# A change to a kernel

A Trainium2 kernel in raw Bass. Each change is traced through the code before it is run; then its result is given, and at the end why.

## The inputs

From the reference program:

~~~python
kernel_name = 'mk_hybrid_d1_jaxref_r8_847b2b'
~~~

The reference program's inputs, by name, type and shape:

~~~text
L0_attn_a_x: float32 [1, 1024, 256]
L0_attn_a_qkv_w: float32 [768, 256]
L0_attn_a_qkv_norm_w: float32 [256]
L0_attn_a_proj_w: float32 [256, 256]
L0_attn_a_proj_norm_w: float32 [256]
L0_attn_a_norm_w: float32 [256]
L0_attn_a_s: float32 [16]
L0_attn_b_wq: float32 [256, 256]
L0_attn_b_wk: float32 [256, 256]
L0_attn_b_wv: float32 [256, 256]
L0_attn_b_wo: float32 [256, 256]
L0_attn_b_fq1_w: float32 [16, 16]
L0_attn_b_fq1_b: float32 [16]
L0_attn_b_fq2_w: float32 [16, 16]
L0_attn_b_fq2_b: float32 [16]
L0_attn_b_fk1_w: float32 [16, 16]
L0_attn_b_fk1_b: float32 [16]
L0_attn_b_fk2_w: float32 [16, 16]
L0_attn_b_fk2_b: float32 [16]
L0_attn_b_norm_w: float32 [16]
L0_ffn_router_w: float32 [256, 8]
L0_ffn_router_b: float32 [8]
L0_ffn_expert_w: float32 [8, 256, 256]
L0_ffn_expert_b: float32 [8, 256]
L0_ffn_out_w: float32 [256, 256]
L0_ffn_out_b: float32 [256]
~~~

## The kernel

This version passes the check below. Parts that the changes do not touch are left out, as marked.

~~~python
from contextlib import ExitStack
import numpy as np
import concourse.bass as bass
from concourse import mybir
F32 = mybir.dt.float32
F32R = mybir.dt.float32r
U32 = mybir.dt.uint32
ALU = mybir.AluOpType
ACT = mybir.ActivationFunctionType
AX = mybir.AxisListType
P = 128
T = 1024
D = 256
KH = D // P
HEADS = 16
DH = D // HEADS
NT = T // P
E = 8
GROUPS = E * D // 512
SLOTS = HEADS
EPS32 = float(np.finfo(np.float32).eps)
LN_EPS = 1e-5
NORM_EPS = 1e-6
HEAD_EPS = 1e-5
QK_SCALE = DH ** -0.5
C_ID, C_ONE, C_CAUSAL, C_DIFF, C_BLOCK, C_TT, C_PAIR, C_IOTA, C_EVEN, C_ODD, C_SECOND, C_REV, C_END = (
    0, 128, 256, 384, 512, 640, 768, 896, 904, 905, 906, 907, 908)
S_DECAY, S_HNORM, S_ROUTER, S_S, S_END = 0, 2, 3, 19, 35
R_QKVN, R_NORM, R_PROJN, R_B1, R_B2, R_OUTB, R_RB, R_END = (
    0, 256, 512, 768, 1280, 1792, 2048, 2056)
def head_of(j, i):
    return 8 * (i // 2) + 2 * j + i % 2
def build(nc, x, cst, small, rows, wqkv, wproj, bdiag, wq, wk, wv, wo, wexp, bexp, wout, out):
    with ExitStack() as ctx:
        def sb(name, shape, dt=F32):
            return ctx.enter_context(nc.sbuf_tensor(name, shape, dt))
        def sem(name):
            return ctx.enter_context(nc.semaphore(name))
        def psum(name, shape):
            return ctx.enter_context(nc.psum_tensor(name, shape, F32))
        S = psum("S", [P, 4 * 512])
        TA = psum("TA", [P, 512])
        TF = psum("TF", [P, 512])
        EX = psum("EX", [P, 2, 512])
# ... lines 45 to 107 left out
        z2 = sb("z2", [P, D])
        sq = sb("sq", [P, D])
        sq2 = sb("sq2", [P, D])
        sums = sb("sums", [P, 2])
        u1 = sb("u1", [P, 1])
        u2 = sb("u2", [P, HEADS])
        r2 = sb("r2", [P, HEADS])
        r2m = sb("r2m", [P, 1])
# ... lines 116 to 151 left out
        at_st, at_mv, at_u, at_rs, at_h, at_hT, at_hi, at_lo = (
            sem("at_st"), sem("at_mv"), sem("at_u"), sem("at_rs"), sem("at_h"), sem("at_hT"), sem("at_hi"), sem("at_lo"))
        at_proj, at_projv, at_f, at_qk, at_v, at_turned, at_qT, at_kT, at_ql, at_kl = (
            sem("at_proj"), sem("at_projv"), sem("at_f"), sem("at_qk"), sem("at_v"), sem("at_turned"), sem("at_qT"), sem("at_kT"),
            sem("at_ql"), sem("at_kl"))
        at_sc, at_p, at_kv, at_ocopy, at_o, at_state, at_sbd = sem("at_sc"), sem("at_p"), sem("at_kv"), sem("at_ocopy"), sem("at_o"), sem("at_state"), sem("at_sbd")
        at_sq, at_z1, at_u1, at_u2, at_r2, at_z2, at_zT, at_zhi, at_zlo, at_y, at_x = (
            sem("at_sq"), sem("at_z1"), sem("at_u1"), sem("at_u2"), sem("at_r2"), sem("at_z2"), sem("at_zT"),
            sem("at_zhi"), sem("at_zlo"), sem("at_y"), sem("at_x"))
        f_st, f_mv, f_u, f_rs, f_xn, f_xr, f_T, f_hi, f_lo, f_lg = (
# ... lines 162 to 172 left out
        G_STEPS = 8
        def since(eng, s, n):
            if not isinstance(n, int) or n > 0:
                eng.wait_ge(s, n)
        def steps(eng, step, between):
            step(0, "a", None, "a", False, False)
            between()
            step(1, "a", "a", "a", True, False)
            with eng.Fori(2, NT - 1) as n:
                step(n, "a", "a", "a", True, True)
            step(NT - 1, "a", "a", "b", True, True)
            step(NT, "b", "a", "b", True, True)
            with eng.Fori(NT + 1, 2 * NT - 1) as n:
                step(n, "b", "b", "b", True, True)
            step(2 * NT - 1, "b", "b", None, True, True)
            step(2 * NT, None, "b", None, True, True)
            step(2 * NT + 1, None, None, None, False, True)
        block = ctx.enter_context(nc.Block())
        @block.sync
# ... lines 192 to 212 left out
        def _(pool):
# ... lines 214 to 220 left out
            def start(kind, n):
                since(pool, at_v, n)
                since(pool, at_u, n + 1)
                if kind == "a":
                    pool.tensor_tensor(rs_a[:], var_a[:], mhalf[:, 0:1], ALU.pow).then_inc(s_pow, 1)
                    pool.wait_ge(s_pow, n + 1)
                    pool.tensor_tensor(rs_a[:], rs_a[:], wmean[:, 0:1], ALU.mult).then_inc(at_rs, 1)
                else:
                    pool.tensor_tensor(rs_a[:], var_a[:], mhalf[:, 0:1], ALU.pow).then_inc(at_rs, 1)
            def decayed_k(n):
                since(pool, at_qk, 2 * n + 2)
                pool.tensor_tensor(kl[:].rearrange("p (h d) -> p h d", d=DH),
                                   qk[:, D:2 * D].rearrange("p (h d) -> p h d", d=DH),
                                   lam_k[:].unsqueeze(2).to_broadcast([P, HEADS, DH]), ALU.mult).then_inc(at_kl, 1)
            def decayed_q(n):
                since(pool, at_qT, n + 1)
                pool.tensor_tensor(qTl[:], qT[:], lam_q[:], ALU.mult).then_inc(at_ql, 1)
            def products(n):
                since(pool, at_f, n - NT + 1)
                pool.tensor_tensor(qk[:, 0:D], f1[:, 0:D], f2[:, 0:D], ALU.mult).then_inc(at_qk, 1)
            def norms(kind, n):
                if kind == "a":
                    since(pool, at_u2, n + 1)
                    pool.tensor_tensor(r2[:, 0:1], u2[:, 0:1], mhalf[:, 0:1], ALU.pow).then_inc(s_pow2, 1)
                    pool.wait_ge(s_pow2, n + 1)
                    pool.tensor_tensor(r2m[:], r2[:, 0:1], wmean[:, 1:2], ALU.mult).then_inc(at_r2, 1)
                else:
                    since(pool, at_u2, n + 1)
                    pool.tensor_tensor(r2[:], u2[:], mhalf[:], ALU.pow).then_inc(at_r2, 1)
            def own_heads(kind, n):
                since(pool, at_state, n + 1)
                state, sbd = (state_a, sbd_a) if kind == "a" else (state_b, sbd_b)
                pool.tensor_tensor(sbd[:], state[:], c[:, C_BLOCK:C_BLOCK + P].unsqueeze(1).to_broadcast([P, KH, P]),
                                   ALU.mult).then_inc(at_sbd, 1)
            def root_x(n):
                since(pool, f_u, n + 1)
                pool.tensor_tensor(rs_f[:], var_f[:], mhalf[:, 0:1], ALU.pow).then_inc(f_rs, 1)
            def biased_x(u):
                since(pool, f_x, u)
                pool.tensor_tensor(xr[:], xc[:], rw[:, R_OUTB:R_OUTB + D], ALU.add).then_inc(f_xr, 1)
            def step(n, kind, last, front, mix, tail):
                if front:
                    start(front, n + 1)
                if last:
                    root_x(n - 1)
                if kind:
                    own_heads(kind, n)
                if front == "a":
                    decayed_k(n + 1)
                if front == "b":
                    products(n + 1)
                if kind:
                    norms(kind, n)
                if front == "a":
                    decayed_q(n + 1)
                if mix:
                    biased_x(n - 1)
            def between():
                pool.wait_ge(ld_rows, 16)
                pool.wait_ge(s_ehi, 1)
                pool.tensor_tensor(we_lo[:, 1, :], we_f[:, 1, :], we_hi[:, 1, :].bitcast(F32),
                                   ALU.subtract).then_inc(s_elo, 1)
# ... lines 283 to 294 left out
        def _(act):
# ... lines 296 to 310 left out
            def second_ternary():
                act.wait_ge(s_mean, 2)
                act.activation(tern2, wproj_f[:].rearrange("p k n -> p (k n)"), ACT.Copy,
                               scale=wscale[:, 1:2]).then_inc(s_scaled, 1)
            def hi_h(n):
                since(act, at_hT, n + 1)
                act.activation(h_hi[:], S[:, 0:D], ACT.Copy).then_inc(at_hi, 1)
            def hi_x(u):
                since(act, f_T, u + 1)
                act.activation(x_hi[:], TF[:, D:2 * D], ACT.Copy).then_inc(f_hi, 1)
            def evac_qk(kind, n):
                since(act, at_rs, n + 1)
                if kind == "a":
                    since(act, at_proj, n + 1)
                    act.activation(qk[:, 0:D], S[:, 0:D], ACT.Copy, scale=rs_a[:, 0:1]).then_inc(at_qk, 1)
                    act.activation(qk[:, D:2 * D], S[:, D:2 * D], ACT.Copy, scale=rs_a[:, 0:1]).then_inc(at_qk, 1)
            def evac_v(kind, n):
                v0 = 2 * D if kind == "a" else 4 * D
                since(act, at_projv, n + 1)
                act.activation(v[:], S[:, v0:v0 + D], ACT.Copy, scale=rs_a[:, 0:1]).then_inc(at_v, 1)
            def evac_qT(n):
                since(act, at_turned, 2 * n + 1)
                act.activation(qT[:], S[:, 1536:1536 + D].rearrange("p (k t) -> p k t", k=KH), ACT.Copy).then_inc(at_qT, 1)
            def squares(kind, n):
                since(act, at_o, n + 1)
                if kind == "a":
                    act.activation(o_sb[:], TA[:, 0:D], ACT.Copy).then_inc(at_ocopy, 1)
                    since(act, at_ocopy, n + 1)
                    act.activation(sq[:], o_sb[:], ACT.Square, accum_out=sums[:, 0:1]).then_inc(at_sq, 1)
                    since(act, at_z1, n + 1)
                    act.activation(sq2[:], z1[:], ACT.Square, accum_out=sums[:, 1:2]).then_inc(s_sq2, 1)
                else:
                    act.activation(sq[:], TA[:, 0:D], ACT.Square).then_inc(at_sq, 1)
            def hi_z(n):
                since(act, at_zT, n + 1)
                act.activation(z_hi[:], TA[:, 0:D], ACT.Copy).then_inc(at_zhi, 1)
            def tanh(u):
                since(act, f_d, u + 1)
                act.activation(th[:], dl[:], ACT.Tanh, scale=0.5).then_inc(f_th, 1)
            def gelu(u, g):
                since(act, f_ex, GROUPS * u + g + 1)
                act.activation(hb[:, g, :], EX[:, g % 2, :], ACT.Gelu_apprx_tanh).then_inc(f_gelu, 1)
            def hi_a(u):
                since(act, f_aT, u + 1)
                act.activation(a_hi[:], TF[:, 0:D], ACT.Copy).then_inc(f_ahi, 1)
            def step(n, kind, last, front, mix, tail):
                if tail:
                    gelu(n - 2, 2)
                if mix:
                    hi_x(n - 1)
                if front:
                    hi_h(n + 1)
                if tail:
                    gelu(n - 2, 3)
                if front:
                    evac_qk(front, n + 1)
                if mix:
                    tanh(n - 1)
                    gelu(n - 1, 0)
                if tail:
                    hi_a(n - 2)
                if kind:
                    squares(kind, n)
                if front:
                    evac_v(front, n + 1)
                if mix:
                    gelu(n - 1, 1)
                if front:
                    evac_qT(n + 1)
                if kind:
                    hi_z(n)
            def between():
                act.activation(wr_hi[:], sm[:, S_ROUTER:S_ROUTER + KH * E].rearrange("p (k e) -> p k e", k=KH), ACT.Copy)
                act.activation(pair[:], c[:, C_PAIR:C_PAIR + P], ACT.Copy)
                act.wait_ge(ld_be, 16)
                act.wait_ge(s_fill, 1)
                act.activation(be[0:2, :], be_f[:], ACT.Copy).then_inc(s_be, 1)
                act.wait_ge(ld_wout, 16)
                act.activation(wout_hi[:], wout_f[:], ACT.Copy)
                act.wait_ge(ld_b, 16 * 5)
                act.activation(wb_hi[:, :, 4 * D:5 * D], wv_f[:], ACT.Copy)
                act.wait_ge(s_fold, 1)
                act.activation(wb_hi[:, :, 0:4 * D], S[:].rearrange("p (k n) -> p k n", k=KH), ACT.Copy)
                act.wait_ge(s_wos, 1)
                act.activation(wo_hi[:], wo_s[:], ACT.Copy).then_inc(s_bhi, 1)
            act.wait_ge(ld_wproj, 16)
            second_ternary()
            hi_h(0)
            evac_qk("a", 0)
            evac_v("a", 0)
            evac_qT(0)
            act.wait_ge(ld_e, 16)
            act.activation(we_hi[:], we_f[:], ACT.Copy).then_inc(s_ehi, 1)
            steps(act, step, between)
        @block.tensor
        def _(pe):
            pe.wait_ge(ld_c, 16)
            for m in range(2):
                pe.wait_ge(s_abs, m + 1)
                pe.matmul((TA, TF)[m][:, 0:1], c[:, C_ONE:C_ONE + P], absum[:, m:m + 1], start=True, stop=True).then_inc(s_sum, 1)
            def turn_h(n):
                since(pe, at_h, n + 1)
                since(pe, at_p, 2 * n - 1)
                for k in range(KH):
                    last = pe.transpose(S[:, P * k:P * k + P], hn[:, P * k:P * k + P], ident)
                last.then_inc(at_hT, 1)
            def project(kind, n, part):
                if part == "qk":
                    since(pe, at_hi, n + 1)
                    since(pe, at_lo, n + 1)
                w_hi, w_lo, width = (wqkv_t, None, 3 * D) if kind == "a" else (wb_hi, wb_lo, 5 * D)
                passes = [(h_hi, w_hi), (h_lo, w_hi)] + ([(h_hi, w_lo)] if w_lo is not None else [])
                n0, n1, done = (0, width - D, at_proj) if part == "qk" else (width - D, width, at_projv)
                for k in range(KH):
                    for i, (h, w) in enumerate(passes):
                        for c0 in range(n0, n1, 512):
                            c1 = min(c0 + 512, n1)
                            last = pe.matmul(S[:, c0:c1], h[:, P * k:P * k + P], w[:, k, c0:c1],
                                             start=(k == 0 and i == 0), stop=(k == KH - 1 and i == len(passes) - 1))
                last.then_inc(done, 1)
            def turn_qk(n):
                since(pe, at_qk, 2 * n + 2)
                for base, m in ((1536, 0), (0, 1)):
                    for f in range(KH):
                        last = pe.transpose(S[:, base + P * f:base + P * f + P],
                                            qk[:, D * m + P * f:D * m + P * f + P], ident)
                    last.then_inc(at_turned, 1)
            def scores(n, half, u=None):
                if half == 0:
                    since(pe, at_qT, n + 1)
                    since(pe, at_kT, n + 1)
                    since(pe, at_v, n + 1)
                for m in range(8):
                    i, j = m // 2, 2 * half + m % 2
                    rows_j = slice(32 * j, 32 * j + 32)
                    last = pe.matmul(S[:, 512 * j + P * i:512 * j + P * i + P], kT[rows_j, i % 2, i // 2, :],
                                     qT[rows_j, i // 2, :], start=True, stop=True)
                    if m == 7:
                        last.then_inc(at_sc, 1)
                    elif u is not None:
                        expert(u, 2 + half, m)
            def state_products(kind, n):
                since(pe, at_x, n)
                since(pe, at_sbd, n + 1)
                q, sbd = (qT, sbd_b) if kind == "b" else (qTl, sbd_a)
                if kind == "a":
                    since(pe, at_ql, n + 1)
                    since(pe, at_kl, n + 1)
                for f in range(KH):
                    pe.matmul(TA[:, P * f:P * f + P], q[:, f, :], sbd[:, f, :], start=(f == 0), stop=False,
                              skip_group_check=True)
                for f in range(KH):
                    lhs = qk[:, D + P * f:D + P * f + P] if kind == "b" else kl[:, P * f:P * f + P]
                    last = pe.matmul(TA[:, D + P * f:D + P * f + P], lhs, v[:, P * f:P * f + P], start=False, stop=True,
                                     skip_group_check=True)
                last.then_inc(at_kv, 1)
            def heads(n, half, u=None):
                if half == 0:
                    since(pe, at_state, n + 1)
                since(pe, at_p, 2 * n + 1 + half)
                for m in range(8):
                    j, i = 2 * half + m // 4, m % 4
                    h = head_of(j, i)
                    last = pe.matmul(TA[:, DH * h:DH * h + DH], pr[:, 4 * j + i, :], v[:, DH * h:DH * h + DH],
                                     start=False, stop=True, skip_group_check=True)
                    if m < 7 and u is not None:
                        expert(u, half, m)
                if half == 1:
                    last.then_inc(at_o, 1)
            def turn_z(n):
                since(pe, at_z2, n + 1)
                for k in range(KH):
                    last = pe.transpose(TA[:, P * k:P * k + P], z2[:, P * k:P * k + P], ident)
                last.then_inc(at_zT, 1)
            def project_out(kind, n):
                since(pe, at_zhi, n + 1)
                since(pe, at_zlo, n + 1)
                w_hi, w_lo = (wproj_t, None) if kind == "a" else (wo_hi, wo_lo)
                passes = [(z_hi, w_hi), (z_lo, w_hi)] + ([(z_hi, w_lo)] if w_lo is not None else [])
                for k in range(KH):
                    for i, (z, w) in enumerate(passes):
                        last = pe.matmul(TA[:, D:2 * D], z[:, P * k:P * k + P], w[:, k, :],
                                         start=(k == 0 and i == 0), stop=(k == KH - 1 and i == len(passes) - 1))
                last.then_inc(at_y, 1)
            def turn_x(u):
                since(pe, f_xn, u + 1)
                for k in range(KH):
                    last = pe.transpose(TF[:, D + P * k:D + P * k + P], xn[:, P * k:P * k + P], ident)
                last.then_inc(f_T, 1)
            def router(u):
                since(pe, f_hi, u + 1)
                since(pe, f_lo, u + 1)
                for k in range(KH):
                    for i, (h, w) in enumerate(((x_hi, wr_hi), (x_hi, wr_lo), (x_lo, wr_hi))):
                        last = pe.matmul(TF[:, D:D + E], h[:, P * k:P * k + P], w[:, k, :],
                                         start=(k == 0 and i == 0), stop=(k == KH - 1 and i == 2))
                last.then_inc(f_lg, 1)
            def expert(u, g, m):
                cols = slice(512 * g, 512 * g + 512)
                if m == 0:
                    since(pe, f_gelu, GROUPS * u + g - 1)
                    pe.matmul(EX[:, g % 2, :], pair[:], be[:, cols], start=True, stop=False)
                else:
                    k, i = (m - 1) // 3, (m - 1) % 3
                    h, w = ((x_hi, we_hi), (x_hi, we_lo), (x_lo, we_hi))[i]
                    last = pe.matmul(EX[:, g % 2, :], h[:, P * k:P * k + P], w[:, k, cols],
                                     start=False, stop=(m == 6))
                    if m == 6:
                        last.then_inc(f_ex, 1)
            def experts(u, g):
                for m in range(7):
                    expert(u, g, m)
            def turn_a(u, last_tile):
                since(pe, f_acc, E * u + E)
                if not last_tile:
                    since(pe, f_g, G_STEPS * (u + 1) + 1)
                for k in range(KH):
                    last = pe.transpose(TF[:, P * k:P * k + P], acc[:, 1, P * k:P * k + P], ident)
                last.then_inc(f_aT, 1)
            def mix_out(u):
                since(pe, f_ahi, u + 1)
                since(pe, f_alo, u + 1)
                for k in range(KH):
                    for i, (h, w) in enumerate(((a_hi, wout_hi), (a_hi, wout_lo), (a_lo, wout_hi))):
                        last = pe.matmul(TF[:, 0:D], h[:, P * k:P * k + P], w[:, k, :],
                                         start=(k == 0 and i == 0), stop=(k == KH - 1 and i == 2))
                last.then_inc(f_y, 1)
            def step(n, kind, last, front, mix, tail):
                if kind:
                    scores(n, 0, n - 2 if tail else None)
                elif tail:
                    experts(n - 2, 2)
                if last:
                    project_out(last, n - 1)
                if kind:
                    scores(n, 1, n - 2 if tail else None)
                elif tail:
                    experts(n - 2, 3)
                if mix:
                    turn_x(n - 1)
                if front:
                    turn_h(n + 1)
                if kind:
                    state_products(kind, n)
                if front:
                    project(front, n + 1, "qk")
                if mix:
                    router(n - 1)
                if kind:
                    heads(n, 0, n - 1 if mix else None)
                elif mix:
                    experts(n - 1, 0)
                if tail:
                    turn_a(n - 2, not mix)
                if kind:
                    heads(n, 1, n - 1 if mix else None)
                elif mix:
                    experts(n - 1, 1)
                if front:
                    project(front, n + 1, "v")
                if tail:
                    mix_out(n - 2)
                if front:
                    turn_qk(n + 1)
                if kind:
                    turn_z(n)
            def between():
                pe.wait_ge(ld_b, 16 * 5)
                since(pe, at_qT, 2)
                since(pe, at_kT, 2)
                for k in range(KH):
                    for m, w in enumerate((wq_n, wk_n, wq_n, wk_n)):
                        for f in range(KH):
                            last = pe.matmul(S[:, 1024 * k + D * m + P * f:1024 * k + D * m + P * f + P],
                                             w[:, f, P * k:P * k + P], bd[:, m, :], start=True, stop=True)
                last.then_inc(s_fold, 1)
                pe.wait_ge(s_blo, 1)
                pe.wait_ge(s_bhi, 1)
                pe.wait_ge(s_elo, 2)
                pe.wait_ge(s_be, 2)
            pe.wait_ge(s_tern, 1)
            turn_h(0)
            project("a", 0, "qk")
            project("a", 0, "v")
            turn_qk(0)
            pe.wait_ge(s_tern, 2)
            steps(pe, step, between)
        @block.vector
        def _(dve):
            dve.wait_ge(ld_sm, 16)
            dve.tensor_scalar(neg_s[:], sm[:, S_S:S_S + HEADS], -1.0, None, ALU.mult).then_inc(s_neg, 1)
            dve.tensor_scalar(neg_sf[:], sm[:, S_DECAY:S_DECAY + KH], -1.0, None, ALU.mult).then_inc(s_neg, 1)
            def mean_magnitude(m, loaded, w, count):
                dve.wait_ge(loaded, 16)
                dve.tensor_reduce(absum[:, m:m + 1], w[:].rearrange("p k n -> p (k n)"), AX.X, ALU.add,
                                  apply_absolute_value=True).then_inc(s_abs, 1)
                dve.wait_ge(s_sum, m + 1)
                dve.tensor_scalar(wmean[:, m:m + 1], (TA, TF)[m][:, 0:1], 1.0 / count, 1e-5, ALU.mult,
                                  ALU.max).then_inc(s_lt, 1)
                dve.wait_ge(s_lt, 2 * m + 1)
                dve.reciprocal(wscale[:, m:m + 1], wmean[:, m:m + 1]).then_inc(s_mean, 1)
            def ternary(m, src, width, dst):
                dve.wait_ge(s_scaled, m + 1)
                dve.tensor_scalar(tern_lt[:, 0:width], src, -0.5, None, ALU.is_lt).then_inc(s_lt, 1)
                dve.wait_ge(s_lt, 2 * m + 2)
                dve.scalar_tensor_tensor(out=dst, in0=src, scalar=0.5, in1=tern_lt[:, 0:width], op0=ALU.is_gt,
                                         op1=ALU.subtract).then_inc(s_tern, 1)
            def tile_of(kind, n):
                src, slot = (xs, n) if kind == "a" else (xf, n - NT)
                return src[:, slot, :] if isinstance(slot, int) else src[:, bass.ds(slot, 1), :]
            def prep(kind, n):
                xt = tile_of(kind, n)
                dve.bn_stats(st_a[:], xt).then_inc(at_st, 1)
                since(dve, at_st, n + 1)
                dve.sem_inc(passed, 1)
                dve.bn_aggr(mv_a[:], st_a[:]).then_inc(at_mv, 1)
                since(dve, at_mv, n + 1)
                if kind == "a":
                    dve.tensor_scalar(var_a[:], mv_a[:, 1:2], 1.0 + EPS32, LN_EPS * EPS32, ALU.mult,
                                      ALU.add).then_inc(at_u, 1)
                    since(dve, at_hT, n)
                    dve.scalar_tensor_tensor(out=hn[:], in0=xt, scalar=mv_a[:, 0:1], in1=rw[:, R_QKVN:R_QKVN + D],
                                             op0=ALU.subtract, op1=ALU.mult).then_inc(at_h, 1)
                else:
                    dve.tensor_scalar(var_a[:], mv_a[:, 1:2], LN_EPS, None, ALU.add).then_inc(at_u, 1)
                    since(dve, at_hT, n)
                    dve.tensor_scalar(hn[:], xt, mv_a[:, 0:1], None, ALU.subtract).then_inc(at_h, 1)
            def lo_h(n):
                since(dve, at_hi, n + 1)
                dve.tensor_tensor(h_lo[:], S[:, 0:D], h_hi[:].bitcast(F32), ALU.subtract).then_inc(at_lo, 1)
            def features(n):
                since(dve, at_rs, n + 1)
                since(dve, at_proj, n + 1)
                dve.scalar_tensor_tensor(out=f1[:], in0=S[:, 0:512], scalar=rs_a[:, 0:1], in1=rw[:, R_B1:R_B1 + 512],
                                         op0=ALU.mult, op1=ALU.add)
                dve.scalar_tensor_tensor(out=f2[:], in0=S[:, 512:1024], scalar=rs_a[:, 0:1],
                                         in1=rw[:, R_B2:R_B2 + 512], op0=ALU.mult, op1=ALU.add).then_inc(at_f, 1)
                since(dve, at_f, n - NT + 1)
                dve.tensor_tensor(qk[:, D:2 * D], f1[:, D:2 * D], f2[:, D:2 * D], ALU.mult).then_inc(at_qk, 1)
            def even_odd_k(n):
                since(dve, at_turned, 2 * n + 2)
                dve.tensor_tensor(kT[:].rearrange("p e k t -> p e (k t)"),
                                  S[:, 0:D].unsqueeze(1).to_broadcast([P, 2, D]),
                                  c[:, C_EVEN:C_EVEN + 2].unsqueeze(2).to_broadcast([P, 2, D]),
                                  ALU.mult).then_inc(at_kT, 1)
            def mask(kind, n, half):
                if True:
                    since(dve, at_sc, 2 * n + 1 + half)
                    m = (decay[:, 8 * half:8 * half + 8, :] if kind == "a" else
                         causal.unsqueeze(1).to_broadcast([P, 8, P]))
                    dve.tensor_tensor(pr[:, 8 * half:8 * half + 8, :],
                                      S[:, 1024 * half:1024 * half + 1024].rearrange("p (s t) -> p s t", t=P), m,
                                      ALU.mult).then_inc(at_p, 1)
            def outputs(kind, n):
                if kind == "a":
                    since(dve, at_ocopy, n + 1)
                    dve.tensor_tensor(z2[:], o_sb[:], norm2[:], ALU.mult).then_inc(at_z2, 1)
                    dve.tensor_tensor(z1[:], o_sb[:], rw[:, R_NORM:R_NORM + D], ALU.mult).then_inc(at_z1, 1)
                    since(dve, at_sq, n + 1)
                    dve.tensor_scalar(u1[:], sums[:, 0:1], EPS32 / D, EPS32 * NORM_EPS / QK_SCALE ** 2, ALU.mult,
                                      ALU.add).then_inc(at_u1, 1)
                    since(dve, s_sq2, n + 1)
                    since(dve, at_u1, n + 1)
                    dve.scalar_tensor_tensor(out=u2[:, 0:1], in0=sums[:, 1:2], scalar=1.0 / D, in1=u1[:],
                                             op0=ALU.mult, op1=ALU.add).then_inc(at_u2, 1)
                else:
                    since(dve, at_sq, n + 1)
                    dve.tensor_reduce(u2[:], sq[:].rearrange("p (h d) -> p h d", d=DH), AX.X, ALU.add).then_inc(at_u1, 1)
                    since(dve, at_u1, n + 1)
                    dve.tensor_scalar(u2[:], u2[:], 1.0 / DH, HEAD_EPS / QK_SCALE ** 2, ALU.mult,
                                      ALU.add).then_inc(at_u2, 1)
                    since(dve, at_r2, n + 1)
                    dve.tensor_tensor(z2[:].rearrange("p (h d) -> p h d", d=DH),
                                      TA[:, 0:D].rearrange("p (h d) -> p h d", d=DH),
                                      r2[:].unsqueeze(2).to_broadcast([P, HEADS, DH]), ALU.mult).then_inc(at_z2, 1)
            def add_state(kind, n):
                since(dve, at_sbd, n + 1)
                since(dve, at_kv, n + 1)
                if kind == "a":
                    for f in range(KH):
                        last = dve.scalar_tensor_tensor(
                            out=state_a[:, f, :], in0=state_a[:, f, :], scalar=lam_p[:, f:f + 1],
                            in1=TA[:, D + P * f:D + P * f + P], op0=ALU.mult, op1=ALU.add)
                    last.then_inc(at_state, 1)
                else:
                    dve.tensor_tensor(state_b[:], state_b[:], TA[:, D:2 * D].rearrange("p (f t) -> p f t", f=KH),
                                      ALU.add).then_inc(at_state, 1)
            def lo_z(n):
                since(dve, at_zhi, n + 1)
                dve.tensor_tensor(z_lo[:], TA[:, 0:D], z_hi[:].bitcast(F32), ALU.subtract).then_inc(at_zlo, 1)
            def residual_a(kind, n):
                xt = tile_of(kind, n)
                since(dve, f_xr, n)
                since(dve, at_y, n + 1)
                if kind == "a":
                    since(dve, at_r2, n + 1)
                    dve.scalar_tensor_tensor(out=xc[:], in0=TA[:, D:2 * D], scalar=r2m[:, 0:1], in1=xt,
                                             op0=ALU.mult, op1=ALU.add).then_inc(at_x, 1)
                else:
                    dve.tensor_tensor(xc[:], TA[:, D:2 * D], xt, ALU.add).then_inc(at_x, 1)
            def stats_x(u):
                since(dve, at_x, u + 1)
                dve.bn_stats(st_f[:], xc[:]).then_inc(f_st, 1)
                since(dve, f_st, u + 1)
                dve.sem_inc(passed, 1)
                dve.bn_aggr(mv_f[:], st_f[:]).then_inc(f_mv, 1)
                since(dve, f_mv, u + 1)
                dve.tensor_scalar(var_f[:], mv_f[:, 1:2], LN_EPS, None, ALU.add).then_inc(f_u, 1)
            def norm_x(u):
                since(dve, f_T, u)
                since(dve, f_rs, u + 1)
                dve.tensor_scalar(xn[:], xc[:], mv_f[:, 0:1], rs_f[:, 0:1], ALU.subtract, ALU.mult).then_inc(f_xn, 1)
            def lo_x(u):
                since(dve, f_hi, u + 1)
                dve.tensor_tensor(x_lo[:], TF[:, D:2 * D], x_hi[:].bitcast(F32), ALU.subtract).then_inc(f_lo, 1)
            def choose(u):
                since(dve, f_lg, u + 1)
                dve.tensor_tensor(lg[:], TF[:, D:D + E], rw[:, R_RB:R_RB + E], ALU.add).then_inc(f_g, 1)
                since(dve, f_g, G_STEPS * u + 1)
                dve.sem_inc(passed, 1)
# ... lines 731 to 736 left out
                since(dve, f_th, u + 1)
                dve.tensor_scalar(g12[:, 0:1], th[:], 0.5, 0.5, ALU.mult, ALU.add)
                dve.tensor_scalar(g12[:, 1:2], th[:], -0.5, 0.5, ALU.mult, ALU.add).then_inc(f_g, 1)
                since(dve, f_g, G_STEPS * u + 5)
                for i in range(2):
                    dve.tensor_scalar(oh[:, i, :], c[:, C_IOTA:C_IOTA + E], ixf[:, i:i + 1], g12[:, i:i + 1],
                                      ALU.is_equal, ALU.mult).then_inc(f_g, 1)
                since(dve, f_g, G_STEPS * u + 7)
                dve.tensor_tensor(gates[:], oh[:, 0, :], oh[:, 1, :], ALU.add).then_inc(f_g, 1)
                since(dve, f_g, G_STEPS * u + 8)
            def combine(u, g):
                since(dve, f_gelu, GROUPS * u + g + 1)
                for e in (2 * g, 2 * g + 1):
                    h = hb[:, g, D * (e % 2):D * (e % 2) + D]
                    if e == 0:
                        since(dve, f_aT, u)
                        dve.tensor_scalar(acc[:, 0, :], h, gates[:, 0:1], None, ALU.mult).then_inc(f_acc, 1)
                    else:
                        since(dve, f_acc, E * u + e)
                        dve.scalar_tensor_tensor(out=acc[:, e % 2, :], in0=h, scalar=gates[:, e:e + 1],
                                                 in1=acc[:, (e + 1) % 2, :], op0=ALU.mult, op1=ALU.add).then_inc(f_acc, 1)
            def lo_a(u):
                since(dve, f_ahi, u + 1)
                dve.tensor_tensor(a_lo[:], TF[:, 0:D], a_hi[:].bitcast(F32), ALU.subtract).then_inc(f_alo, 1)
            def residual_f(u):
                xt = xf[:, u, :] if isinstance(u, int) else xf[:, bass.ds(u, 1), :]
                since(dve, f_xr, u + 1)
                since(dve, f_y, u + 1)
                dve.tensor_tensor(xt, TF[:, 0:D], xr[:], ALU.add).then_inc(f_x, 1)
            def step(n, kind, last, front, mix, tail):
                if front:
                    prep(front, n + 1)
                if last:
                    residual_a(last, n - 1)
                    stats_x(n - 1)
                if kind:
                    mask(kind, n, 0)
                if last:
                    norm_x(n - 1)
                if tail:
                    combine(n - 2, 2)
                if mix:
                    lo_x(n - 1)
                if front:
                    lo_h(n + 1)
                if kind:
                    add_state(kind, n)
                    mask(kind, n, 1)
                if tail:
                    combine(n - 2, 3)
                if front == "b":
                    features(n + 1)
                if mix:
                    choose(n - 1)
                    combine(n - 1, 0)
                if tail:
                    lo_a(n - 2)
                if kind:
                    outputs(kind, n)
                if mix:
                    combine(n - 1, 1)
                if tail:
                    residual_f(n - 2)
                if front:
                    even_odd_k(n + 1)
                if kind:
                    lo_z(n)
            def between():
                dve.wait_ge(s_ehi, 1)
                dve.tensor_tensor(we_lo[:, 0, :], we_f[:, 0, :], we_hi[:, 0, :].bitcast(F32),
                                  ALU.subtract).then_inc(s_elo, 1)
                dve.wait_ge(ld_b, 16 * 5)
                dve.tensor_scalar(wo_s[:], wo_f[:], sm[:, S_HNORM:S_HNORM + 1], None, ALU.mult).then_inc(s_wos, 1)
                dve.wait_ge(s_be, 1)
                dve.scalar_tensor_tensor(out=be[0:2, :], in0=be[0:2, :].bitcast(F32),
                                         scalar=c[0:2, C_SECOND:C_SECOND + 1], in1=be_f[:], op0=ALU.mult,
                                         op1=ALU.add).then_inc(s_be, 1)
                dve.wait_ge(s_bhi, 1)
                dve.tensor_tensor(wr_lo[:], sm[:, S_ROUTER:S_ROUTER + KH * E].rearrange("p (k e) -> p k e", k=KH),
                                  wr_hi[:].bitcast(F32), ALU.subtract)
                dve.tensor_tensor(wout_lo[:], wout_f[:], wout_hi[:].bitcast(F32), ALU.subtract)
                dve.tensor_tensor(wb_lo[:, :, 4 * D:5 * D], wv_f[:], wb_hi[:, :, 4 * D:5 * D].bitcast(F32),
                                  ALU.subtract)
                dve.tensor_tensor(wb_lo[:, :, 0:4 * D], S[:].rearrange("p (k n) -> p k n", k=KH),
                                  wb_hi[:, :, 0:4 * D].bitcast(F32), ALU.subtract)
                dve.wait_ge(s_wos, 1)
                dve.tensor_tensor(wo_lo[:], wo_s[:], wo_hi[:].bitcast(F32), ALU.subtract).then_inc(s_blo, 1)
                dve.wait_ge(ld_rows, 16)
            mean_magnitude(0, ld_wqkv, wqkv_f, 3 * D * D)
            dve.wait_ge(ld_x0, 16)
# ... lines 827 to 831 left out
            ternary(1, tern2, KH * D, wproj_t[:].rearrange("p k n -> p (k n)"))
            even_odd_k(0)
            dve.wait_ge(s_exp, 1)
            dve.tensor_tensor(decay[:], decay[:], causal.unsqueeze(1).to_broadcast([P, SLOTS, P]),
# ... lines 836 to 840 left out
def halves(a):
    return np.ascontiguousarray(a.reshape(KH, P, -1).transpose(1, 0, 2))
def constants():
    p, t = np.arange(P)[:, None], np.arange(P)[None, :]
    a = np.zeros((P, C_END), np.float32)
    a[:, C_ID:C_ID + P] = p == t
    a[:, C_ONE:C_ONE + P] = 1
    a[:, C_CAUSAL:C_CAUSAL + P] = p <= t
    a[:, C_DIFF:C_DIFF + P] = np.maximum(t - p, 0)
    a[:, C_BLOCK:C_BLOCK + P] = p // DH == t // DH
    a[:, C_TT:C_TT + P] = t
    a[0:2, C_PAIR:C_PAIR + P] = 1
    a[:, C_IOTA:C_IOTA + E] = np.arange(E)
    a[:, C_EVEN:C_EVEN + 1] = p // DH % 2 == 0
    a[:, C_ODD:C_ODD + 1] = p // DH % 2 == 1
    a[1, C_SECOND] = -1
    a[:, C_REV:C_REV + 1] = P - p
    return a
def kernel(**inputs):
# ... lines 860 to 862 left out
    A, B, F = "L0_attn_a_", "L0_attn_b_", "L0_ffn_"
    small = np.zeros((P, S_END), np.float32)
    small[:, S_DECAY:S_DECAY + KH] = np.repeat(a[A + "s"], DH).reshape(KH, P).T
    small[:, S_HNORM] = np.tile(a[B + "norm_w"], P // DH)
    small[:, S_ROUTER:S_S] = halves(a[F + "router_w"]).reshape(P, KH * E)
    small[:, S_S:S_END] = a[A + "s"]
    rows = np.concatenate([
        a[A + "qkv_norm_w"], a[A + "norm_w"], a[A + "proj_norm_w"],
        np.tile(a[B + "fq1_b"], HEADS), np.tile(a[B + "fk1_b"], HEADS),
        np.tile(a[B + "fq2_b"], HEADS), np.tile(a[B + "fk2_b"], HEADS),
        a[F + "out_b"], a[F + "router_b"]])[None, :]
    bdiag = np.zeros((P, 4, P), np.float32)
    for m, name in enumerate(("fq1_w", "fk1_w", "fq2_w", "fk2_w")):
        for h in range(P // DH):
            bdiag[DH * h:DH * h + DH, m, DH * h:DH * h + DH] = a[B + name].T
    experts = a[F + "expert_w"].transpose(1, 0, 2).reshape(D, E * D)
    arrays = {
# ... lines 880 to 885 left out
    arrays = {f"in_{k}": np.ascontiguousarray(w) for k, w in arrays.items()}
    nc = bacc.Bacc("TRN2", target_bir_lowering=False, num_devices=1)
    args = [nc.dram_tensor(k, w.shape, mybir.dt.from_np(w.dtype), kind="ExternalInput").ap() for k, w in arrays.items()]
    args.append(nc.dram_tensor("out_0", (1, T, D), F32, kind="ExternalOutput").ap())
# ... lines 890 to 893 left out
~~~

## The check

Each version is built for the chip and then run in the instruction-level simulator with its race detector on. The run must end, and the outputs must be finite and agree with the reference within bounds. A version can fail by a data race, a semaphore race, a deadlock, NaN or inf, wrong values, a read of memory that it has not written, or a refusal by the build. The simulator fills memory that was never written with NaN and refuses most reads of bytes that still belong to an earlier tile. The race detector takes semaphore waits and drains, with what follows from them, as order. Queue order serves between TensorE's matmuls and transposes, except in the row-tile case below; on another engine it does not order a compute instruction's write after an earlier compute instruction's read, whatever the distance. It also counts as data races, when nothing orders them, two engines on one PSUM bank and 32-partition quadrant, reads included; two matmuls from different row tiles of one tiling mode into one bank and quadrant; and two Pool instructions in which different Q7 cores both read or both write the same 16 partitions, the cores being counted from each operand's start partition. A wait on an engine's compute instruction covers its earlier compute instructions. Most reads of SBUF or PSUM bytes last written under another tensor's name are refused, padding included.

## Change 1, to the kernel above

~~~diff
--- before.py
+++ after.py
@@ -337,10 +337,11 @@
                     act.activation(o_sb[:], TA[:, 0:D], ACT.Copy).then_inc(at_ocopy, 1)
                     since(act, at_ocopy, n + 1)
                     act.activation(sq[:], o_sb[:], ACT.Square, accum_out=sums[:, 0:1]).then_inc(at_sq, 1)
+                else:
+                    act.activation(sq[:], TA[:, 0:D], ACT.Square).then_inc(at_sq, 1)
+            def squares_z(n):
                     since(act, at_z1, n + 1)
                     act.activation(sq2[:], z1[:], ACT.Square, accum_out=sums[:, 1:2]).then_inc(s_sq2, 1)
-                else:
-                    act.activation(sq[:], TA[:, 0:D], ACT.Square).then_inc(at_sq, 1)
             def hi_z(n):
                 since(act, at_zT, n + 1)
                 act.activation(z_hi[:], TA[:, 0:D], ACT.Copy).then_inc(at_zhi, 1)
@@ -354,6 +355,8 @@
                 since(act, f_aT, u + 1)
                 act.activation(a_hi[:], TF[:, 0:D], ACT.Copy).then_inc(f_ahi, 1)
             def step(n, kind, last, front, mix, tail):
+                if last:
+                    hi_z(n - 1)
                 if tail:
                     gelu(n - 2, 2)
                 if mix:
@@ -372,13 +375,12 @@
                 if kind:
                     squares(kind, n)
                 if front:
+                    evac_qT(n + 1)
                     evac_v(front, n + 1)
+                if kind == "a":
+                    squares_z(n)
                 if mix:
                     gelu(n - 1, 1)
-                if front:
-                    evac_qT(n + 1)
-                if kind:
-                    hi_z(n)
             def between():
                 act.activation(wr_hi[:], sm[:, S_ROUTER:S_ROUTER + KH * E].rearrange("p (k e) -> p k e", k=KH), ACT.Copy)
                 act.activation(pair[:], c[:, C_PAIR:C_PAIR + P], ACT.Copy)
@@ -435,7 +437,7 @@
                         last = pe.transpose(S[:, base + P * f:base + P * f + P],
                                             qk[:, D * m + P * f:D * m + P * f + P], ident)
                     last.then_inc(at_turned, 1)
-            def scores(n, half, u=None):
+            def scores(n, half, u=None, last_z=False):
                 if half == 0:
                     since(pe, at_qT, n + 1)
                     since(pe, at_kT, n + 1)
@@ -449,6 +451,8 @@
                         last.then_inc(at_sc, 1)
                     elif u is not None:
                         expert(u, 2 + half, m)
+                    if m == 3 and last_z:
+                        turn_z(n - 1)
             def state_products(kind, n):
                 since(pe, at_x, n)
                 since(pe, at_sbd, n + 1)
@@ -537,8 +541,10 @@
                 last.then_inc(f_y, 1)
             def step(n, kind, last, front, mix, tail):
                 if kind:
-                    scores(n, 0, n - 2 if tail else None)
+                    scores(n, 0, n - 2 if tail else None, last is not None)
                 elif tail:
+                    if last:
+                        turn_z(n - 1)
                     experts(n - 2, 2)
                 if last:
                     project_out(last, n - 1)
@@ -567,13 +573,10 @@
                 elif mix:
                     experts(n - 1, 1)
                 if front:
+                    turn_qk(n + 1)
                     project(front, n + 1, "v")
                 if tail:
                     mix_out(n - 2)
-                if front:
-                    turn_qk(n + 1)
-                if kind:
-                    turn_z(n)
             def between():
                 pe.wait_ge(ld_b, 16 * 5)
                 since(pe, at_qT, 2)
@@ -666,6 +669,14 @@
                     since(dve, at_ocopy, n + 1)
                     dve.tensor_tensor(z2[:], o_sb[:], norm2[:], ALU.mult).then_inc(at_z2, 1)
                     dve.tensor_tensor(z1[:], o_sb[:], rw[:, R_NORM:R_NORM + D], ALU.mult).then_inc(at_z1, 1)
+                else:
+                    since(dve, at_sq, n + 1)
+                    dve.tensor_reduce(u2[:], sq[:].rearrange("p (h d) -> p h d", d=DH), AX.X, ALU.add).then_inc(at_u1, 1)
+                    since(dve, at_u1, n + 1)
+                    dve.tensor_scalar(u2[:], u2[:], 1.0 / DH, HEAD_EPS / QK_SCALE ** 2, ALU.mult,
+                                      ALU.add).then_inc(at_u2, 1)
+            def output_scales(kind, n):
+                if kind == "a":
                     since(dve, at_sq, n + 1)
                     dve.tensor_scalar(u1[:], sums[:, 0:1], EPS32 / D, EPS32 * NORM_EPS / QK_SCALE ** 2, ALU.mult,
                                       ALU.add).then_inc(at_u1, 1)
@@ -674,11 +685,6 @@
                     dve.scalar_tensor_tensor(out=u2[:, 0:1], in0=sums[:, 1:2], scalar=1.0 / D, in1=u1[:],
                                              op0=ALU.mult, op1=ALU.add).then_inc(at_u2, 1)
                 else:
-                    since(dve, at_sq, n + 1)
-                    dve.tensor_reduce(u2[:], sq[:].rearrange("p (h d) -> p h d", d=DH), AX.X, ALU.add).then_inc(at_u1, 1)
-                    since(dve, at_u1, n + 1)
-                    dve.tensor_scalar(u2[:], u2[:], 1.0 / DH, HEAD_EPS / QK_SCALE ** 2, ALU.mult,
-                                      ALU.add).then_inc(at_u2, 1)
                     since(dve, at_r2, n + 1)
                     dve.tensor_tensor(z2[:].rearrange("p (h d) -> p h d", d=DH),
                                       TA[:, 0:D].rearrange("p (h d) -> p h d", d=DH),
@@ -767,6 +773,7 @@
                 if front:
                     prep(front, n + 1)
                 if last:
+                    lo_z(n - 1)
                     residual_a(last, n - 1)
                     stats_x(n - 1)
                 if kind:
@@ -793,14 +800,14 @@
                     lo_a(n - 2)
                 if kind:
                     outputs(kind, n)
+                if front:
+                    even_odd_k(n + 1)
+                if kind:
+                    output_scales(kind, n)
                 if mix:
                     combine(n - 1, 1)
                 if tail:
                     residual_f(n - 2)
-                if front:
-                    even_odd_k(n + 1)
-                if kind:
-                    lo_z(n)
             def between():
                 dve.wait_ge(s_ehi, 1)
                 dve.tensor_tensor(we_lo[:, 0, :], we_f[:, 0, :], we_hi[:, 0, :].bitcast(F32),
~~~

### Trace

Step 1. Hunks in the diff's order.
- ACT `squares`: the sum of squares of `z1` moves into `squares_z(n)` (`sq2`, `sums[:, 1:2]`, `at_z1`, `s_sq2`).
- ACT `step`: `hi_z(n - 1)` opens the next step. `evac_qT(n + 1)` now precedes `evac_v(front, n + 1)`, and `squares_z(n)` follows for kind "a".
- PE `scores`: gains `last_z`; `turn_z(n - 1)` is issued after m == 3 (TA, `at_zT`).
- PE `step`: passes the flag. At step 16 `turn_z(15)` precedes `experts(14, 2)`. `turn_qk(n + 1)` now precedes `project(front, n + 1, "v")`, and the closing `turn_z(n)` goes.
- DVE `outputs`: splits into `outputs` and `output_scales` (`u1`, `u2`, `sums`, `z2`, `at_u1`, `at_u2`, `at_z2`).
- DVE `step`: `lo_z(n - 1)` comes before `residual_a`, and `even_odd_k(n + 1)` sits between `outputs` and `output_scales`.

Step 2. Does delaying `squares_z` endanger `z1` or `sums`? In step n, DVE writes `z1` and increments `at_z1`; ACT waits for n + 1. DVE rewrites `z1` one step later, after its own `since(dve, s_sq2, n + 1)` in `output_scales(n)`. ACT rewrites `sums[:, 0:1]` in `squares(n+1)` after `at_o` n + 2. That follows PE `heads`, which waited for `at_state` n + 2, a DVE instruction later than `output_scales(n)`. The Trainium skill's PSUM page puts completion increments on the producing instruction, and the check lets a wait on a compute instruction cover its engine's earlier compute instructions. This closes.

Step 3. Can the ACT, PE and DVE openings of a step deadlock? Take n = 1: ACT waits for `at_zT` >= 1. PE reaches `turn_z(0)` inside `scores(1, 0)`, which needs `at_qT`, `at_kT` and `at_v` >= 2, all produced in step 0. It also needs `at_z2` >= 1, from `outputs("a", 0)`. Then ACT gives `at_zhi` 1, `lo_z(0)` gives `at_zlo` 1, `project_out` runs, and `residual_a` gets `at_y` 1.
For a middle step n = 5, `expert(3, 2, 0)` waits for `f_gelu` >= 4*3+1 = 13, met by `gelu(3, 0)` in ACT's step 4. The `expert(3, 3, 0)` wait is 14, met by `gelu(3, 1)` at the end of that step. Neither needs ACT's step 5. At step 16, `turn_z(15)` needs `at_z2` 16 from step 15. No cycle appears.

Step 4. Does moving `even_odd_k(n + 1)` ahead of `output_scales(n)` close a cycle? It waits for `at_turned` 2n + 4, which PE gives after `heads(n, 1)` and `at_qk` 2n + 4. In kind "a" those increments come from ACT `evac_qk`, before `squares`. In kind "b" they come from DVE `features` and Pool `products`, and Pool runs `products(n + 1)` before `norms(n)`. Nothing there awaits `at_u2` of tile n. ACT's `squares_z(n)` waits for `at_z1`, already issued in `outputs`. No cycle.

Step 5. Is TA shared by two engines at once? `turn_z(n-1)` waits for `at_z2` n, which follows `at_ocopy` in kind "a". In kind "b" it is the DVE read itself, after `at_sq`. `hi_z` waits for `at_zT`, `lo_z` for `at_zhi`, and `project_out` for both `at_zhi` and `at_zlo`. `residual_a` waits for `at_y`, and `state_products(n)` has `since(pe, at_x, n)`. Scores between these touch only S. TA closes. `z_hi` and `z_lo` are rewritten only after `turn_z(n)`, later in PE order than `project_out(n-1)`. `z2` is rewritten after `at_o` n + 1 in the same chain.

Step 6. Does the swap of `turn_qk` and the v projection collide in S? `turn_qk` writes columns 1536:1792 (bank 3) and 0:256 (bank 0). The v projection writes 512:768 (bank 1) for "a" and 1024:1280 (bank 2) for "b". ACT `evac_qT` reads bank 3 and `even_odd_k` reads bank 0, so these are disjoint from the v bank. In "b", `features` reads banks 0 and 1, but `turn_qk` waits for `at_qk`, after those reads. In steady state the next writer of the v bank is `scores(n+1, 0)` or later, and it has `since(pe, at_v, n + 1)` for its tile. This closes inside the loop.

Step 7. `scores` is not the only writer of S after a step, because `between()` runs after step 0. PE there has:
`pe.wait_ge(ld_b, 16 * 5)`, `since(pe, at_qT, 2)`, `since(pe, at_kT, 2)`,
then matmuls into `S[:, 1024 * k + D * m + P * f:...]`. For k = 0, m = 2, f = 0 that is columns 512:640, and f = 1 gives 640:768. That is exactly bank 1, where v of tile 1 lies.

Who still reads it? ACT in step 0 runs `evac_v("a", 1)` with `v0 = 2 * D = 512`, reading `S[:, 512:768]`, all 128 partitions. It increments `at_v` to 2. PE's fold does not wait for `at_v`.

Step 8. Did another wait cover that read? Before the change ACT issued `evac_v(1)` and then `evac_qT(1)`, so `at_qT` >= 2 covered the v read. Now ACT issues `evac_qT(1)` first: the second increment of `at_qT` comes from an instruction ahead of `evac_v(1)` and says nothing about it. `at_kT` 2 comes from DVE `even_odd_k(1)`, whose chain is `at_turned` 4 plus DVE's earlier work. That includes `outputs("a", 0)`, fed by `at_ocopy` 1, which ACT gives before `evac_v(1)`. Nothing in it waits for `at_v` 2.

The removed PE `turn_z(0)` waited for `at_z2` 1, which follows ACT's `o_sb` copy, also earlier than `evac_v(1)`; it would not help. `ld_b` counts weight loads; its issuing lines are left out, and it is used everywhere as a load count. PE's next `at_v` wait is in `scores(1, 0)`, after the fold.

Step 9. Is the overlap real in time? PE's `project("a", 1, "v")` is its last work of step 0, and ACT can start `evac_v(1)` only when that ends. PE then needs `at_qT` and `at_kT`, whose inputs came from `turn_qk(1)`, issued before the v projection. Both may be met by then, so the fold may write bank 1 as ACT reads it. Even if `ld_b` is late, no semaphore orders the read before the write. The PSUM page calls a TensorE write beside a ScalarE read of one bank and quadrant a collision. The unordered pair exists on every schedule.

Step 10. Other places in `between`: ACT and DVE read S after `s_fold`, and PE waits for `s_blo` and `s_bhi` before `scores(1, 0)`. TA holds tile 0's o, and the fold leaves it alone. No earlier fault appears, and the order chains of steps 2 to 6 hold. The forecast is a data race on `S[:, 512:768]` between ACT's `evac_v("a", 1)` and PE's fold matmuls; wrong v values in tile 1 would be only a consequence.

Verdict before the run: it fails with a data race (chance of passing: 4 in 100).

### Result

The version failed with a data race.

~~~text
PsumBankConflict: PSUM bank conflict (core 0): PE WRITE(S) and the earlier Activation READ(S) both use PSUM bank 1, partitions 0-31, and nothing orders them: the earlier instruction is Activation instruction #35 and engine PE is only synchronized with Activation instructions through #34.
Prior Instruction I-310 : ACT Activation wait:S[at_projv]>=2 out=[dt.float32@v_set:[[256, 128], [1, 256]]] in=[dt.float32@S_set+512:[[2048, 128], [1, 256]], 0, dt.float32@rs_a_set:[[1, 128], [1, 1]], 0] func=ActivationFunctionType.Copy  update:S[at_v]++1
Current Instruction I-663 :  PE Matmult out=[dt.float32@S_set+512:[[2048, 128], [1, 128]]] in=[dt.float32@bd_set+256:[[512, 128], [1, 128]], dt.float32@wq_n_set:[[512, 128], [1, 128]]] start_tensor_calc=True stop_tensor_calc=True tile_size=(128, 128) tile_position=(0, 0) 
~~~

## Trying a fix

Steps 7 and 8 of the trace already found this fault: Activation #35 (I-310) is `evac_v("a", 1)`, reading `S_set+512`, and I-663 is the fold matmul for k = 0, m = 2, f = 0. PE is synchronized only through #34, likely `evac_qT(1)`, so the fold must also wait for `at_v` 2.

~~~diff
--- before.py
+++ after.py
@@ -580,4 +580,5 @@
             def between():
                 pe.wait_ge(ld_b, 16 * 5)
+                since(pe, at_v, 2)
                 since(pe, at_qT, 2)
                 since(pe, at_kT, 2)
~~~

The second `at_v` increment is attached to I-310 itself, so the wait orders the bank 1 read before every fold matmul. Beyond the `at_qT` 2 that the fold already awaits, it needs only `at_projv` 2, which PE issues before `between()`, so it closes no cycle. Later tiles already meet `at_v` in `scores` before their v bank is rewritten. The remaining risk is a fault in the moved `turn_z`, `hi_z` and `lo_z` that the early stop hid; the printed chains appear closed. Chance of passing: 90 in 100.

The patched version passed the check.

The run confirms that the added `at_v` wait removes the reported conflict and that no second fault lay behind it in the simulator; the patched version was not run on a chip. It cures the fault. The fold gives up any overlap with `evac_v("a", 1)`, even in banks 0, 2 and 3, which that read does not touch. The whole reordering stays; no hunk was tested alone.

## Why change 1 failed

The deciding rule comes from the check: a wait on an engine's compute instruction covers its earlier compute instructions, not later ones. Before the change `evac_v` was issued ahead of `evac_qT`, so PE's `at_qT` 2 wait protected the v read.

A chip would be exposed too. The PSUM page says such a collision mostly gives the reader wrong data, and even without overlap in time the fold could replace v before it is read.

The trace in hindsight. Steps 7 and 8 decided it. Step 8 touches `ld_b`, whose issuing lines are left out; the message confirms that it supplied no order after the read. The failing run left the deadlock and TA doubts of steps 3 to 5 open. The patched version keeps those changes and adds only the `at_v` wait, and its pass shows that the simulator accepts them.

To carry over. When two instructions on one engine are swapped, list every wait on the one that used to be last, including one-off code between loop steps, and check whether it also covered the other's reads and writes. Where it did and a conflicting access follows, in PSUM or in SBUF, that access needs an order of its own after the instruction that is now last.
